# A change to a kernel

A Trainium2 kernel in Tile for eight cores. Each change is traced through the code before it is run; then its result is given, and at the end why.

## The inputs

From the reference program:

~~~python
kernel_name = 'mk_conv_attn_hybrid_d2_conv_nchw256_r4_57004c'
~~~

The reference program's inputs, by name, type and shape, before any split over the cores:

~~~text
x: bfloat16 [8, 64, 56, 56]
L0_conv_weight: bfloat16 [64, 576]
L1_attn_Wq: bfloat16 [64, 64]
L1_attn_bq: bfloat16 [64]
L1_attn_Wk: bfloat16 [64, 64]
L1_attn_bk: bfloat16 [64]
L1_attn_Wv: bfloat16 [64, 64]
L1_attn_bv: bfloat16 [64]
L1_ffn_gate_w: bfloat16 [64, 16]
L1_ffn_gate_b: bfloat16 [16]
L1_ffn_w1: bfloat16 [16, 64, 128]
L1_ffn_w2: bfloat16 [16, 64, 128]
L1_ffn_w3: bfloat16 [16, 128, 64]
~~~

## The kernel

This version passes the check below.

~~~python
import numpy as np
import concourse.bass as bass
from concourse import mybir
BF = mybir.dt.bfloat16
F32 = mybir.dt.float32
FH = mybir.dt.float16
I32 = mybir.dt.int32
U16 = mybir.dt.uint16
AF = mybir.ActivationFunctionType
ALU = mybir.AluOpType
AX = mybir.AxisListType
HW = 3136
NB = 7
QB = 448
NK = 25
TT_ = 112
E = 16
def input_shard_spec():
    return {"x": (("core_a", "core_b", "hbm"), None, None, None)}
def bc(ap, dim, n):
    u = ap.unsqueeze(dim)
    s = list(u.shape)
    s[dim] = n
    return u.broadcast_to(s)
def kernel(tc, ins, outs):
    nc = tc.nc
    V, S, G, P, Y = nc.vector, nc.scalar, nc.gpsimd, nc.tensor, nc.sync
    x = ins["x"][0].rearrange("c h w -> c (h w)")
    out = outs[0]
    ident_np = np.eye(128, dtype=np.float32)
    cent_np = np.zeros((128, 64), np.float32)
    cent_np[:64] = np.eye(64) - 1.0 / 64
    g4_np = np.zeros((128, 128), np.float32)
    for p in range(128):
        for m in range(128):
            if p // 4 == (m % 64) // 2:
                g4_np[p, m] = 0.25
    cf_np = np.concatenate([ident_np, g4_np], axis=1)
    cb_np = np.concatenate([ident_np, cent_np], axis=1)
    st_np = np.zeros((128, 64), np.float32)
    st_np[:64], st_np[64:] = np.eye(64), np.eye(64)
    cb_np = np.concatenate([cb_np, st_np], axis=1)
    cf_d = nc.inline_tensor(cf_np, name="cf_const")
    cb_d = nc.inline_tensor(cb_np, name="cb_const")
    ch_np, CH = consts16()
    ch_d = nc.inline_tensor(ch_np, name="ch_const")
    cr_np = np.zeros((128, 135), np.float32)
    for p in range(112):
        cr_np[p, p % 16:128:16] = 1
        cr_np[p, 128 + p // 16] = 1
    cr_d = nc.inline_tensor(cr_np, name="cr_const")
    from contextlib import ExitStack
    with ExitStack() as st:
        cst = st.enter_context(tc.sbuf_pool(name="cst", bufs=1))
        big = st.enter_context(tc.sbuf_pool(name="big", bufs=1))
        wk = st.enter_context(tc.sbuf_pool(name="wk", bufs=2))
        pS = st.enter_context(tc.psum_pool(name="ps_s", bufs=2))
        pU = st.enter_context(tc.psum_pool(name="ps_u", bufs=1))
        pM = st.enter_context(tc.psum_pool(name="ps_m", bufs=1))
        turn, spare = [0], [False]
        def bank(name):
            turn[0] = (turn[0] + 1) % (4 if spare[0] else 3)
            if turn[0] == 3:
                return pU.tile([128, 512], F32, name=name, tag="U")
            return pM.tile([128, 512], F32, name=name, tag="m%d" % turn[0])
        def bank2(name):
            return pS.tile([128, 2, 512], F32, name=name, tag="sp")
        pst = ExitStack()
        pro = pst.enter_context(tc.sbuf_pool(name="pro", bufs=1))
        x128 = pro.tile([128, 1568], BF, name="x128")
        Y.dma_start(out=x128[:], in_=x.rearrange("c (t f) -> (c t) f", t=2))
        xr = big.tile([128, HW], BF, name="xr")
        cf = cst.tile([128, 256], F32, name="cf")
        G.dma_start(out=cf[:], in_=cf_d[:, :])
        cb = cst.tile([128, 256], BF, name="cb")
        G.dma_start(out=cb[:], in_=cb_d[:, :])
        cw = cst.tile([64, 576], BF, name="cw")
        S.dma_start(out=cw[:], in_=ins["L0_conv_weight"][:, :])
        identf, g4 = cf[:, 0:128], cf[:, 128:256]
        ident, cent = cb[:, 0:128], cb[0:64, 128:192]
        stk = cb[:, 192:256]
        qkv = cst.tile([64, 3, 64], BF, name="qkv")
        for i, n in enumerate(("Wq", "Wk", "Wv")):
            Y.dma_start(out=qkv[:, i, :], in_=ins["L1_attn_" + n][:, :])
        bqv = cst.tile([64, 1], BF, name="bqv")
        Y.dma_start(out=bqv[:], in_=ins["L1_attn_bq"][:].unsqueeze(1))
        S.dma_start(out=xr[0:64, :], in_=x)
        Y.dma_start(out=xr[64:128, :], in_=x)
        warm = cst.tile([128, 512], BF, name="warm")
        V.memset(warm[:], 0.0)
        onesf = cst.tile([128, 1], F32, name="onesf")
        G.memset(onesf[:], 1.0)
        eps5 = cst.tile([128, 1], F32, name="eps5")
        G.memset(eps5[:], 1e-5)
        sq0 = cst.tile([128, 1], F32, name="sq0")
        S.activation(sq0[:], eps5[:], AF.Sqrt)
        xp = pro.tile([128, 58, 58], FH, name="xp")
        G.memset(xp[0:64, 0, :], 0.0)
        G.memset(xp[0:64, 57, :], 0.0)
        G.memset(xp[64:128, 56:58, :], 0.0)
        G.memset(xp[:, :, 0:1], 0.0)
        G.memset(xp[:, :, 57:58], 0.0)
        tT = big.tile([64, HW], FH, name="tT")
        xaug = big.tile([128, NK, 64], FH, name="xaug")
        G.memset(xaug[:, :, 63:64], 1.0)
        kT = big.tile([128, HW], FH, name="kT")
        qT = big.tile([128, HW], FH, name="qT")
        lq = cst.tile([64, 2, 64], FH, name="lq")
        waug = cst.tile([128, 65], F32, name="waug")
        G.memset(waug[:], 0.0)
        ch = cst.tile([128, ch_np.shape[1]], FH, name="ch")
        cr = cst.tile([128, 135], F32, name="cr")
        gw = cst.tile([128, E], BF, name="gw")
        gb = cst.tile([128, E], BF, name="gb")
        wpad = cst.tile([128, 2, E, 256], BF, name="wpad")
        w3d = cst.tile([128, E, 2, 64], BF, name="w3d")
        K = {n: ch[0:p_, o_:o_ + w_] for n, (p_, o_, w_) in CH.items()}
        PEe = mybir.EngineType.PE
        ms = ExitStack()
        ms.enter_context(tc.manual_schedule(engines={PEe, mybir.EngineType.Activation}))
        def heat(n, rhs):
            for _ in range(n):
                P.matmul(wb[:], warm[:, 0:128], rhs, start=True, stop=True)
        bst = cst.tile([128, 4, 6], F32, name="bst")
        for i in range(4):
            V.bn_stats(bst[:, i, :], x128[:, i * 392:(i + 1) * 392])
        mv = cst.tile([128, 2], F32, name="mv")
        V.bn_aggr(mv[:], bst[:].rearrange("p a b -> p (a b)"))
        V.scalar_tensor_tensor(mv[:, 1:2], mv[:, 0:1], mv[:, 0:1], mv[:, 1:2], op0=ALU.mult, op1=ALU.add)
        wb = bank("warm")
        heat(8, warm[:])
        cps = bank("cps")[:].bitcast(BF).rearrange("p (k o) -> p k o", o=64)
        cwv = cw[:].rearrange("o (c t) -> o c t", t=9)
        for kw in range(3):
            P.transpose(cps[0:64, kw, :], cwv[:, :, kw], ident[0:64, 0:64])
            P.transpose(cps[0:64, 3 + kw, :], cwv[:, :, 6 + kw], ident[0:64, 0:64])
            P.transpose(cps[64:128, kw, :], cwv[:, :, 3 + kw], ident[0:64, 0:64])
        gps = bank("gps")
        P.matmul(gps[:, 0:2], g4, mv[:], start=True, stop=True)
        gs = cst.tile([128, 2], F32, name="gs")
        V.tensor_copy(gs[:], gps[:, 0:2])
        gv = cst.tile([128, 4], F32, name="gv")
        V.scalar_tensor_tensor(gv[:, 0:1], gs[:, 0:1], gs[:, 0:1], gs[:, 1:2], op0=ALU.mult, op1=ALU.subtract)
        S.activation(gv[:, 1:2], gv[:, 0:1], AF.Sqrt, bias=eps5[:], scale=-1.0)
        V.reciprocal(gv[:, 2:3], gv[:, 1:2])
        V.scalar_tensor_tensor(gv[:, 3:4], gs[:, 0:1], -1.0, gv[:, 2:3], op0=ALU.mult, op1=ALU.mult)
        cwt = cst.tile([128, 6, 64], BF, name="cwt")
        V.tensor_copy(cwt[0:64, :, :], cps[0:64, 0:6, :])
        V.tensor_copy(cwt[64:128, 0:3, :], cps[64:128, 0:3, :])
        heat(7, xr[:, 0:512])
        xr3 = xr[:].rearrange("p (h w) -> p h w", h=56)
        cuts = [0, 17, 33, 49, 56]
        for s_ in range(4):
            lo, hi = cuts[s_], cuts[s_ + 1]
            V.tensor_scalar(xp[0:64, 1 + lo:1 + hi, 1:57], xr3[0:64, lo:hi], gv[0:64, 2:3], gv[0:64, 3:4], op0=ALU.mult, op1=ALU.add)
            if s_ < 2:
                S.activation(xp[64:128, lo:hi, 1:57], xr3[64:128, lo:hi], AF.Identity, scale=gv[64:128, 2:3], bias=gv[64:128, 3:4])
            else:
                V.tensor_scalar(xp[64:128, lo:hi, 1:57], xr3[64:128, lo:hi], gv[64:128, 2:3], gv[64:128, 3:4], op0=ALU.mult, op1=ALU.add)
        wqa = cst.tile([64, 64], F32, name="wqa")
        wka = cst.tile([64, 64], F32, name="wka")
        wva = cst.tile([64, 64], F32, name="wva")
        for dst, i in ((wqa, 0), (wka, 1), (wva, 2)):
            G.tensor_tensor(dst[:], qkv[:, i, :], qkv[:, i, 63:64].broadcast_to([64, 64]), op=ALU.subtract)
        G.tensor_copy(wqa[:, 63:64], bqv[:])
        wp = pU.tile([128, 512], F32, name="wp", tag="U")
        gm = [cst.tile([64, 64], F32, name=f"gm{i}") for i in range(4)]
        bnd = cst.tile([64, 2], F32, name="bnd")
        g4s = cst.tile([64, 64], F32, name="g4s")
        cv = cst.tile([64, 1], F32, name="cv")
        fl = cst.tile([1, 4], F32, name="fl")
        fli = cst.tile([1, 1], I32, name="fli")
        def bound():
            P.matmul(wp[0:64, 0:64], wqa[:], wka[:], start=True, stop=True)
            P.matmul(wp[0:64, 64:128], qkv[:, 0, :], qkv[:, 1, :], start=True, stop=True)
            P.matmul(wp[0:64, 320:321], qkv[:, 1, :], bqv[:], start=True, stop=True)
            V.tensor_scalar(lq[:], bc(wp[0:64, 0:64], 1, 2), 0.125, None, op0=ALU.mult)
            V.tensor_scalar(gm[0][:], wp[0:64, 64:128], 0.125, None, op0=ALU.mult)
            yield
            for i in range(3):
                P.matmul(wp[0:64, 128 + 64 * i:192 + 64 * i], gm[i][:], gm[i][:], start=True, stop=True)
                V.tensor_copy(gm[i + 1][:], wp[0:64, 128 + 64 * i:192 + 64 * i])
                yield
            V.tensor_tensor(g4s[:], gm[3][:], gm[3][:], op=ALU.mult)
            V.tensor_reduce(bnd[:, 0:1], g4s[:], axis=AX.X, op=ALU.add)
            V.tensor_scalar(cv[:], wp[0:64, 320:321], 0.125, None, op0=ALU.mult)
            V.tensor_tensor(bnd[:, 1:2], cv[:], cv[:], op=ALU.mult)
            yield
            P.matmul(wp[0:1, 322:324], onesf[0:64, :], bnd[:], start=True, stop=True)
            V.tensor_scalar(fl[:, 0:1], wp[0:1, 322:323], 0.0281, None, op0=ALU.is_le)
            V.tensor_scalar(fl[:, 1:2], wp[0:1, 323:324], 5.2, None, op0=ALU.is_le)
            V.tensor_tensor(fl[:, 2:3], fl[:, 0:1], fl[:, 1:2], op=ALU.mult)
            V.tensor_copy(fli[:], fl[:, 2:3])
            yield
            for g in range(2):
                P.matmul(wp[g * 64:(g + 1) * 64, 324:388], wva[:], identf[0:64, 0:64], start=True, stop=True)
            V.tensor_copy(waug[0:63, 0:64], wp[0:63, 324:388])
            V.tensor_copy(waug[64:127, 0:64], wp[64:127, 324:388])
            for g in (63, 127):
                G.dma_start(out=waug[g:g + 1, 0:64], in_=ins["L1_attn_bv"][:].unsqueeze(0))
                Y.dma_start(out=waug[g:g + 1, 64:65], in_=cf[0:1, 0:1])
        bnd_ = bound()
        ngs = [2, 2, 2, 1]
        kks = [[(7 * s_ + i, 128 if 7 * s_ + i < 24 else 64) for i in range(7 if s_ < 3 else 4)] for s_ in range(4)]
        cpt, xct, kpt, vst = {}, {}, {}, {}
        def conv(s_):
            cp = cpt[s_] = bank("cp")
            for k in range(6):
                for g in range(ngs[s_]):
                    b = 2 * s_ + g
                    o = cp[g * 64:(g + 1) * 64, 0:QB]
                    if k < 3:
                        P.matmul(o, cwt[:, k, :], xp[:, 8 * b:8 * b + 8, k:k + 56], start=(k == 0), stop=False)
                    else:
                        P.matmul(o, cwt[0:64, k, :], xp[0:64, 8 * b + 2:8 * b + 10, k - 3:k - 3 + 56], start=False, stop=(k == 5))
            for g in range(ngs[s_]):
                b = 2 * s_ + g
                if g == 0:
                    V.tensor_copy(tT[:, b * QB:(b + 1) * QB], cp[0:64, 0:QB])
                else:
                    S.copy(tT[:, b * QB:(b + 1) * QB], cp[64:128, 0:QB])
        def center(s_):
            xct[s_] = bank("xc")[:, 0:QB].rearrange("p (i c) -> p i c", c=64)
            for i, (k, m) in enumerate(kks[s_]):
                P.matmul(xct[s_][0:m, i, :], xr[0:64, k * 128:k * 128 + m], cent, start=True, stop=False)
                P.matmul(xct[s_][0:m, i, :], tT[:, k * 128:k * 128 + m], cent, start=False, stop=True)
        def spans(s_):
            return [(0, 7, 128)] if s_ < 3 else [(0, 3, 128), (3, 4, 64)]
        def norm_a(s_):
            vst[s_] = wk.tile([128, 3, 7], F32, name="vs")
            sq = wk.tile([128, 7, 64], F32, name="sq")
            for i0, i1, m in spans(s_):
                S.activation(sq[0:m, i0:i1, :], xct[s_][0:m, i0:i1, :], AF.Square)
                V.tensor_reduce(vst[s_][0:m, 0, i0:i1], sq[0:m, i0:i1, :], axis=AX.X, op=ALU.add)
        def norm_b(s_):
            vs = vst[s_]
            for i0, i1, m in spans(s_):
                S.activation(vs[0:m, 1, i0:i1], vs[0:m, 0, i0:i1], AF.Sqrt, bias=eps5[0:m, :], scale=1.0 / 64)
                V.reciprocal(vs[0:m, 2, i0:i1], vs[0:m, 1, i0:i1])
                V.tensor_tensor(xaug[0:m, 7 * s_ + i0:7 * s_ + i1, 0:63], xct[s_][0:m, i0:i1, 0:63],
                                bc(vs[0:m, 2, i0:i1], 2, 63), op=ALU.mult)
        def keys(s_):
            kp = bank2("kp")
            for i, (k, m) in enumerate(kks[s_]):
                for g in range(2):
                    P.matmul(kp[g * 64:(g + 1) * 64, i // 4, (i % 4) * 128:(i % 4) * 128 + m], xaug[0:m, k, :], ident[0:m, 0:m], start=True, stop=True)
            c0 = 896 * s_
            c1 = 512 if s_ < 3 else QB
            V.tensor_copy(kT[:, c0:c0 + c1], kp[:, 0, 0:c1])
            if s_ < 3:
                S.copy(kT[:, c0 + 512:c0 + 896], kp[:, 1, 0:384])
        def query(s_):
            qp = bank2("qp")
            for g in range(ngs[s_]):
                b = 2 * s_ + g
                P.matmul(qp[:, g, 0:QB], lq[:].rearrange('c t d -> c (t d)'), kT[0:64, b * QB:(b + 1) * QB], start=True, stop=True)
                if g == 0:
                    S.copy(qT[:, b * QB:(b + 1) * QB], qp[:, g, 0:QB])
                else:
                    V.tensor_copy(qT[:, b * QB:(b + 1) * QB], qp[:, g, 0:QB])
        def loads():
            G.memset(wpad[64:128, 0, :, :], 0.0)
            wz = G.memset(wpad[0:64, 1, :, :], 0.0)
            with tc.issue_after(getattr(wz, "ins", wz)):
                G.dma_start(out=ch[:], in_=ch_d[:, :])
                G.dma_start(out=cr[:], in_=cr_d[:, :])
            V.tensor_copy(wpad[0:64, 0, 0, 0:256:128], gv[0:64, 2:4])
            V.tensor_copy(wpad[64:128, 1, 0, 0:256:128], gv[64:128, 2:4])
            V.tensor_copy(w3d[:, 0, :, 0], gv[:, 2:4])
            Y.dma_start(out=gw[0:64, :], in_=ins["L1_ffn_gate_w"][:, :])
            Y.dma_start(out=gw[64:128, :], in_=ins["L1_ffn_gate_w"][:, :])
            Y.dma_start(out=gb[:], in_=ins["L1_ffn_gate_b"][:].partition_broadcast(128))
            for g in range(2):
                for j, n in enumerate(("w1", "w2")):
                    Y.dma_start(out=wpad[g * 64:(g + 1) * 64, g, :, j * 128:(j + 1) * 128],
                                in_=ins["L1_ffn_" + n][:, :, :].rearrange("e c h -> c e h"))
            for g in range(2):
                Y.dma_start(out=w3d[:, :, g, :], in_=ins["L1_ffn_w3"][:, :, :].rearrange("e h o -> h e o"))
        nx = lambda: next(bnd_, None)
        conv(0); nx()
        conv(1); nx()
        center(0); norm_a(0); norm_b(0); loads()
        conv(2); nx()
        center(1); norm_a(1); nx()
        keys(0); norm_b(1)
        query(0)
        center(2); norm_a(2); nx()
        conv(3)
        keys(1); norm_b(2)
        query(1); nx()
        center(3); norm_a(3)
        keys(2); norm_b(3)
        S.activation(sq0[0:64, :], vst[3][0:64, 1, 3:4], AF.Exp)
        query(2); nx()
        keys(3)
        query(3)
        safe = nc.values_load(fli[0:1, 0:1], min_val=0, max_val=1)
        ms.close()
        def row_max(k0, m):
            qs = lambda p1: qT[0:p1, bass.ds(k0, m)]
            mx = wk.tile([128, NB], F32, name="mx")
            for b in range(NB):
                rp = bank("rp")[:, 0:QB]
                P.matmul(rp[0:m], qs(64), kT[0:64, b * QB:(b + 1) * QB], start=True, stop=True)
                V.tensor_reduce(mx[0:m, b:b + 1], rp[0:m], axis=AX.X, op=ALU.max)
            nm = wk.tile([128, 128], FH, name="nm")
            V.memset(nm[:], 0.0)
            for c in (63, 127):
                V.tensor_reduce(nm[0:m, c:c + 1], mx[0:m, :], axis=AX.X, op=ALU.max, negate=True)
            rq = bank("rq")
            P.matmul(rq[:, 0:m], nm[0:m, :], ident[0:m, 0:m], start=True, stop=True)
            V.tensor_tensor(qs(128), qs(128), rq[:, 0:m], op=ALU.add)
        with tc.If(safe == 0):
            with tc.For_i(0, 24, 1) as k_:
                row_max(k_ * 128, 128)
            row_max(24 * 128, 64)
        pst.close()
        oall = big.tile([64, HW], BF, name="oall")
        with tc.sbuf_pool(name="ex", bufs=7) as exp_pool, tc.sbuf_pool(name="sbp", bufs=2) as sbp:
            queue, att, live = [], [True], []
            def tick():
                for g in list(queue):
                    try:
                        next(g)
                    except StopIteration:
                        queue.remove(g)
            units = [(b, k) for b in range(NB) for k in range(13)]
            U_, ub_ = {}, {}
            pend = []
            def scores(b, kp_):
                n = 2 if kp_ < 12 else 1
                m = 128 if kp_ < 12 else 64
                sp = bank2("sp")
                for a in range(n):
                    k = 2 * kp_ + a
                    P.matmul(sp[0:m, a, 0:QB], kT[a * 64:(a + 1) * 64, k * 128:k * 128 + m],
                             qT[a * 64:(a + 1) * 64, b * QB:(b + 1) * QB], start=True, stop=True)
                return sp
            def expo(kp_, sp):
                n = 2 if kp_ < 12 else 1
                m = 128 if kp_ < 12 else 64
                pe = exp_pool.tile([128, 2, QB], BF, name="pe")
                S.activation(pe[0:m, 0:n, :], sp[0:m, 0:n, 0:QB], AF.Exp)
                return pe
            def av(b, kp_, pe):
                if kp_ == 0:
                    U_[b] = pU.tile([128, 512], F32, name="U", tag="U")
                n = 2 if kp_ < 12 else 1
                m = 128 if kp_ < 12 else 64
                for a in range(n):
                    k = 2 * kp_ + a
                    P.matmul(U_[b][a * 64:(a + 1) * 64, 0:QB], xaug[0:m, k, :], pe[0:m, a, :],
                             start=(k < 2), stop=(k >= 23))
                if kp_ == 12:
                    ub_[b] = wk.tile([128, QB], F32, name="ub")
                    V.tensor_copy(ub_[b][:], U_[b][:, 0:QB])
                    done(b)
            def post(b, sb, off):
                ub = ub_[b]
                for _ in range(2):
                    yield
                ob = bank("O")
                O = ob[0:TT_, 0:260].rearrange("p (i d) -> p i d", i=4)
                for i in range(4):
                    P.matmul(O[:, i, :], ub[:, i * TT_:(i + 1) * TT_], waug[:], start=True, stop=True)
                tkb = bank("tk")
                for i in range(4):
                    k = 4 * b + i
                    P.matmul(tkb[0:TT_, i * 64:(i + 1) * 64], xr[0:64, k * TT_:(k + 1) * TT_], ident[0:64, 0:64], start=True, stop=False)
                    P.matmul(tkb[0:TT_, i * 64:(i + 1) * 64], tT[:, k * TT_:(k + 1) * TT_], ident[0:64, 0:64], start=False, stop=True)
                rd = wk.tile([TT_, 4], F32, name="rd")
                V.reciprocal(rd[:], O[:, :, 64])
                t2 = wk.tile([TT_, 4, 64], F32, name="t2", bufs=3)
                V.tensor_tensor(t2[:], O[:, :, 0:64], bc(rd[:], 2, 64), op=ALU.mult)
                V.tensor_tensor(t2[:], t2[:], tkb[0:TT_, 0:256].rearrange("p (i c) -> p i c", c=64), op=ALU.add)
                G.tensor_copy(sb["t2b"][:, off:off + 4, :], t2[:])
                st6 = wk.tile([TT_, 4, 6], F32, name="st6")
                mv2 = wk.tile([TT_, 4, 2], F32, name="mv2")
                for i in range(4):
                    V.bn_stats(st6[:, i, :], t2[:, i, :])
                for i in range(4):
                    V.bn_aggr(mv2[:, i, :], st6[:, i, :])
                rs = rsqrt(V, G, wk, mv2[:, :, 1], 1e-5, TT_, 4)
                xf = wk.tile([TT_, 4, 64], F32, name="xf")
                xn = wk.tile([TT_, 4, 2, 64], FH, name="xn")
                for i in range(4):
                    V.tensor_scalar(xf[:, i, :], t2[:, i, :], mv2[:, i, 0:1], rs[:, i:i + 1], op0=ALU.subtract, op1=ALU.mult)
                G.tensor_copy(xn[:, :, 0, :], xf[:])
                G.tensor_tensor(xn[:, :, 1, :], xf[:], xn[:, :, 0, :], op=ALU.subtract)
                for _ in range(7):
                    yield
                xtp = bank("xtp")
                for i in range(4):
                    for g in range(2):
                        P.matmul(xtp[g * 64:(g + 1) * 64, i * TT_:(i + 1) * TT_], xn[:, i, 0, :], ident[0:TT_, 0:TT_], start=True, stop=True)
                V.tensor_copy(sb["xT"][:, off * TT_:(off + 4) * TT_], xtp[:, 0:QB])
                xlp = bank("xlp")
                for i in range(4):
                    P.matmul(xlp[:, i * TT_:(i + 1) * TT_], xn[:, i, :, :].rearrange("p a c -> p (a c)"), ident[0:TT_, 0:TT_], start=True, stop=True)
                for _ in range(2):
                    yield
                xTl = wk.tile([128, QB], FH, name="xTl")
                S.copy(xTl[:], xlp[:, 0:QB])
                for _ in range(2):
                    yield
                lb = bank("lp")
                lp = lb[0:TT_, 0:64].rearrange("p (i e) -> p i e", i=4)
                for i in range(4):
                    P.matmul(lp[:, i, :], xTl[:, i * TT_:(i + 1) * TT_], gw[:], start=True, stop=True)
                lg = wk.tile([TT_, 4, E], F32, name="lg")
                V.tensor_tensor(lg[:], lp, bc(gb[0:TT_, :], 1, 4), op=ALU.add)
                for i in range(4):
                    V.max(sb["m8"][:, off + i, :], lg[:, i, :])
                for i in range(4):
                    V.max_index(sb["mi"][:, off + i, :], sb["m8"][:, off + i, :], lg[:, i, :])
                sb["posts"] += 1
            def experts(sb, nt, q0):
                while sb["posts"] < sb["nb"] or sum(live) > 1:
                    yield
                live.append(1)
                yield
                nch = sb["nch"]
                hc = nch // 2
                fcol = sb["fcol"]
                rcol = sb["rcol"]
                t = lambda nm, sh, dt_=F32: sbp.tile(sh, dt_, name=nm)
                ef = t("ef", [TT_, 2, nt])
                V.tensor_copy(ef[:], sb["mi"][:, :, 0:2].rearrange("p i r -> p r i"))
                dl = t("dl", [TT_, 2, nt])
                V.tensor_tensor(dl[:, 0, :], sb["m8"][:, :, 1], sb["m8"][:, :, 0], op=ALU.subtract)
                oh = t("oh", [TT_, 2, nt, E], FH)
                io16 = K["io64"][0:TT_, 0:E].unsqueeze(1).unsqueeze(1).broadcast_to([TT_, 2, nt, E])
                V.tensor_tensor(oh[:], io16, bc(ef[:], 3, E), op=ALU.is_equal)
                m12 = t("m12", [TT_, nt, E], FH)
                V.tensor_tensor(m12[:], oh[:, 0], oh[:, 1], op=ALU.add)
                for _ in range(3):
                    yield
                S.activation(dl[:, 1, :], dl[:, 0, :], AF.Tanh, scale=0.5)
                d16 = t("d16", [TT_, 2, nt], FH)
                V.tensor_scalar(d16[:, 0, :], dl[:, 1, :], -0.25, 0.25, op0=ALU.mult, op1=ALU.add)
                V.tensor_scalar(d16[:, 1, :], dl[:, 1, :], 0.25, 0.25, op0=ALU.mult, op1=ALU.add)
                cb_ = bank("cnt")
                for i in range(nt):
                    P.matmul(cb_[0:E, 0:1], m12[:, i, :], K["ones"][0:TT_, 0:1], start=(i == 0), stop=(i == nt - 1))
                ct = t("ct", [E, 1])
                V.tensor_copy(ct[:], cb_[0:E, 0:1])
                cc_ = t("cc_", [E, 14])
                V.tensor_scalar(cc_[:], K["th"][0:E, 0:14], ct[:, 0:1], None, op0=ALU.is_lt)
                ce = t("ce", [E, 2])
                V.tensor_reduce(ce[:, 0:1], cc_[:], axis=AX.X, op=ALU.add)
                ceb = t("ceb", [E, 128], FH)
                V.tensor_scalar(ceb[:], K["ones"][0:E, :], ce[:, 0:1], None, op0=ALU.mult)
                for _ in range(2):
                    yield
                rb = bank("rank")
                rp = rb[0:TT_, 0:nt * E]
                m12f = m12[:].rearrange("p i e -> p (i e)")
                P.matmul(rp, K["tri"], m12f, start=True, stop=False, skip_group_check=True)
                for d_ in range(1, nt):
                    P.matmul(rb[0:TT_, d_ * E:nt * E], K["ones"][0:TT_, 0:TT_], m12f[:, 0:(nt - d_) * E], start=False, stop=False, skip_group_check=True)
                P.matmul(rp, ceb[:, 0:TT_], K["su64"][:, 0:nt * E], start=False, stop=True, skip_group_check=True)
                ib = bank("incl")
                P.matmul(ib[0:E, 0:1], K["ui"], ceb[:, 0:1], start=True, stop=True)
                V.tensor_copy(ce[:, 1:2], ib[0:E, 0:1])
                gm_ = t("gm_", [E, 48], FH)
                V.tensor_scalar(gm_[:, 0:nch], K["io64"][0:E, 0:nch], ce[:, 1:2], None, op0=ALU.is_ge)
                tm = t("tm", [TT_, 2, nt, E])
                V.tensor_tensor(tm[:], oh[:], bc(rp.rearrange("p (i e) -> p i e", i=nt), 1, 2), op=ALU.mult)
                pos = t("pos", [TT_, 2, nt])
                V.tensor_reduce(pos[:], tm[:], axis=AX.X, op=ALU.add)
                for _ in range(4):
                    yield
                ib = bank("cnum")
                P.matmul(ib[0:1, 64:64 + nch], K["ones"][0:E, 0:1], gm_[:, 0:nch], start=True, stop=True, skip_group_check=True)
                eid = t("eid", [1, 48], I32)
                V.tensor_scalar(eid[:, 0:nch], ib[0:1, 64:64 + nch], 15.0, 0.0, op0=ALU.min, op1=ALU.max)
                pi = t("pi", [TT_, 3, 2 * nt], I32)
                V.tensor_copy(pi[:, 0, :], pos[:].rearrange("p r i -> p (r i)"))
                V.tensor_scalar(pi[:, 1, :], pi[:, 0, :], 63, None, op0=ALU.bitwise_and)
                V.tensor_scalar(pi[:, 2, :], pi[:, 0, :], 6, None, op0=ALU.arith_shift_right)
                pf = t("pf", [TT_, 2, 2 * nt])
                V.tensor_copy(pf[:], pi[:, 1:3, :])
                ne = 2 * nt
                A = t("A", [TT_, ne, 64], FH)
                for r in range(2):
                    V.tensor_tensor(A[:, r * nt:(r + 1) * nt, :], bc(K["io64"][0:TT_, :], 1, nt), bc(pf[:, 0, r * nt:(r + 1) * nt], 2, 64), op=ALU.is_equal)
                B = t("B", [TT_, ne, 48], FH)
                V.tensor_tensor(B[:, :, 0:nch], bc(K["io64"][0:TT_, 0:nch], 1, ne), bc(pf[:, 1, :], 2, nch), op=ALU.is_equal)
                tk = K["tok"][0:TT_, 0:nt].unsqueeze(1).unsqueeze(3).broadcast_to([TT_, 2, nt, nch])
                G.tensor_tensor(B[:, :, 0:nch].rearrange("p (r i) n -> p r i n", r=2), B[:, :, 0:nch].rearrange("p (r i) n -> p r i n", r=2), tk, op=ALU.mult)
                R = t("R", [TT_, 2, nt, 7])
                V.tensor_tensor(R[:], bc(pos[:], 3, 7), cr[0:TT_, 128:135].unsqueeze(1).unsqueeze(1).broadcast_to([TT_, 2, nt, 7]), op=ALU.mult)
                for _ in range(7):
                    yield
                tb = bank("tokp")
                for j in range(ne):
                    P.matmul(tb[0:64, 0:nch], A[:, j, :], B[:, j, 0:nch], start=(j == 0), stop=(j == ne - 1))
                tks = t("tks", [64, 48], FH)
                V.memset(tks[:, nch:48], 0.0)
                V.tensor_copy(tks[:, 0:nch], tb[0:64, 0:nch])
                for _ in range(2):
                    yield
                fb = bank("fidx")
                fv = fb[:, 0:192].rearrange("p (n a) -> p a n", a=4)
                for a in range(4):
                    P.matmul(fv[:, a, :], K["rep"][:, a * 128:(a + 1) * 128], tks[:], start=True, stop=True)
                fi = t("fi", [128, fcol], U16)
                V.tensor_copy(fi[0:64, :], fb[0:64, 0:fcol])
                V.tensor_copy(fi[64:128, :], fb[64:128, hc * 4:hc * 4 + fcol])
                rbk = bank("ridx")
                P.matmul(rbk[:, 0:ne * 7], cr[0:TT_, 0:128], R[:].rearrange("p r i c -> p (r i c)"), start=True, stop=True)
                ri = t("ri", [128, rcol], U16)
                V.memset(ri[:, nt * 7:rcol], 0)
                V.tensor_copy(ri[0:64, 0:nt * 7], rbk[0:64, 0:nt * 7])
                V.tensor_copy(ri[64:128, 0:nt * 7], rbk[64:128, nt * 7:ne * 7])
                xg = t("xg", [128, fcol * 16], BF)
                for c in range(0, fcol, 60):
                    w = min(60, fcol - c)
                    G.indirect_copy(xg[:, c * 16:(c + w) * 16], sb["xT"][:, :], fi[:, c:c + w], i_know_this_is_slow=True)
                db = bank("dTp")
                P.matmul(db[0:ne, 0:TT_], d16[:].rearrange("p r i -> p (r i)"), ident[0:TT_, 0:TT_], start=True, stop=True)
                dT = t("dT", [ne, TT_], FH)
                V.tensor_copy(dT[:], db[0:ne, 0:TT_])
                for _ in range(6):
                    yield
                ys = t("ys", [128, nch * 64], BF)
                def up(c0, n):
                    if att[0]:
                        hb = bank("h")
                        hv = hb[:].rearrange("p (a n) -> p a n", a=2)
                    else:
                        hv = bank2("h")
                    for c in range(c0, c0 + n):
                        if (c - c0) % 4 == 0:
                            m = min(4, c0 + n - c)
                            _, ev = nc.values_load_multi_w_load_instructions(
                                eid[0:1, c:c + m], engines=[PEe], min_val=0, max_val=15,
                                skip_runtime_bounds_check_because="clamped to [0, 15] by the vector engine when it is written")
                            evs.extend(ev)
                        j = c - c0
                        x0 = (c % hc) * 64
                        for a in range(2):
                            P.matmul(hv[:, a, j * 64:(j + 1) * 64],
                                     wpad[:, c // hc, bass.ds(evs[c], 1), a * 128:(a + 1) * 128].rearrange("p e h -> p (e h)"),
                                     xg[:, x0:x0 + 64], start=True, stop=True)
                        if j % 2 == 1:
                            yield
                    hd.append((hv, c0, n, att[0]))
                def mid():
                    hv, c0, n, tanh = hd.pop(0)
                    w = n * 64
                    h_ = wk.tile([128, 512], BF, name="h_", bufs=5)
                    th = wk.tile([128, 512], BF, name="th")
                    if tanh:
                        S.activation(th[:, 0:w], hv[:, 0, 0:w], AF.Tanh, scale=0.5)
                        u = wk.tile([128, 256], BF, name="u")
                        V.scalar_tensor_tensor(u[:, 0:w], th[:, 0:w], 1.0, hv[:, 0, 0:w], op0=ALU.add, op1=ALU.mult)
                        V.tensor_tensor(h_[:, 0:w], u[:, 0:w], hv[:, 1, 0:w], op=ALU.mult)
                    else:
                        S.activation(th[:, 0:w], hv[:, 0, 0:w], AF.Silu)
                        V.scalar_tensor_tensor(h_[:, 0:w], th[:, 0:w], 2.0, hv[:, 1, 0:w], op0=ALU.mult, op1=ALU.mult)
                    md.append((h_, c0, n))
                def down():
                    yb = bank("yb")
                    first, tot = md[0][1], 0
                    while md and tot + md[0][2] <= 8:
                        h_, c0, n = md.pop(0)
                        for j in range(n):
                            P.matmul(yb[:, tot * 64:(tot + 1) * 64], w3d[:, bass.ds(evs[c0 + j], 1), :, :].rearrange("p e a o -> p (e a o)"),
                                     h_[:, j * 64:(j + 1) * 64], start=True, stop=True)
                            tot += 1
                    if att[0]:
                        V.tensor_copy(ys[:, first * 64:(first + tot) * 64], yb[:, 0:tot * 64])
                    else:
                        S.copy(ys[:, first * 64:(first + tot) * 64], yb[:, 0:tot * 64])
                hd, md, evs = [], [], []
                c0 = 0
                while c0 < nch or hd or md:
                    if md and (sum(m_[2] for m_ in md) > 8 or len(md) > 2 or c0 >= nch and not hd):
                        down()
                    if hd:
                        mid()
                    if c0 < nch:
                        n = min(4 if att[0] else 8, nch - c0)
                        yield from up(c0, n)
                        c0 += n
                    else:
                        yield
                        yield
                yr = t("yr", [128, rcol * 16], BF)
                G.indirect_copy(yr[:], ys[:], ri[:], i_know_this_is_slow=True)
                for _ in range(4):
                    yield
                for h in range(nt // 4):
                    dbb = bank("dB")
                    for i in range(4):
                        k = 4 * h + i
                        P.matmul(dbb[:, i * TT_:(i + 1) * TT_], K["sel%d" % nt][:, k * 128:(k + 1) * 128], dT[:], start=True, stop=True)
                    yd = wk.tile([128, QB], BF, name="yd")
                    V.tensor_tensor(yd[:], yr[:, h * QB:(h + 1) * QB], dbb[:, 0:QB], op=ALU.mult)
                    yield
                    yield
                    fo = bank("fo")
                    P.matmul(fo[0:64, 0:QB], stk, yd[:], start=True, stop=False, skip_group_check=True)
                    for i in range(4):
                        P.matmul(fo[0:64, i * TT_:(i + 1) * TT_], sb["t2b"][:, 4 * h + i, :], ident[0:TT_, 0:TT_], start=False, stop=(i == 3), skip_group_check=True)
                    V.tensor_copy(oall[:, q0 + h * QB:q0 + (h + 1) * QB], fo[0:64, 0:QB])
                    yield
                live.pop()
            sbs, plan = {}, [(0, 1), (1, 2), (3, 2), (5, 1), (6, 1)]
            for b0, nb in plan:
                nt = 4 * nb
                N = nt * TT_
                nch = (2 * N + 16 * 63) // 64
                nch += nch % 2
                sb = dict(nch=nch, fcol=-(-nch * 2 // 3) * 3, rcol=-(-nt * 7 // 3) * 3, nt=nt, b0=b0, nb=nb, posts=0, last=b0 + nb - 1,
                          t2b=sbp.tile([TT_, nt, 64], BF, name="t2b", bufs=4), xT=sbp.tile([128, N], BF, name="xT", bufs=4),
                          m8=sbp.tile([TT_, nt, 8], F32, name="m8", bufs=4), mi=sbp.tile([TT_, nt, 8], mybir.dt.uint32, name="mi", bufs=4))
                for b in range(b0, b0 + nb):
                    sbs[b] = sb
            def pend_av():
                n = 0
                while pend and n < 4 and (n == 0 or pend[0][0] == b0_):
                    b0_ = pend[0][0]
                    av(*pend.pop(0))
                    n += 1
            def done(b):
                sb = sbs[b]
                queue.append(post(b, sb, 4 * (b - sb["b0"])))
                if b == sb["last"]:
                    queue.append(experts(sb, sb["nt"], sb["b0"] * QB))
            with tc.manual_schedule(engines={PEe, mybir.EngineType.Activation}):
                for i in range(0, len(units), 2):
                    cur = [(b, k, scores(b, k)) for b, k in units[i:i + 2]]
                    cur = [(b, k, expo(k, sp)) for b, k, sp in cur]
                    tick()
                    pend_av()
                    pend.extend(cur)
                    tick()
                while pend:
                    pend_av()
                att[0] = False
                spare[0] = True
                while queue:
                    tick()
        every = big.tile([64, 8, HW], BF, name="every")
        with tc.collective(replica_groups=[list(range(8))], shared_outs=[every[:]], sems=1) as cc:
            (recv,) = cc.sems
            cc.remote_dma_broadcast_einops(every[:], oall[:], remote_sem=recv, repeat="R p f -> S p R f")
            cc.wait_inc(recv, 16, acquire=[every[:]])
        ov = out[:, :, :, :].rearrange("b c h w -> c b (h w)")
        Y.dma_start(out=ov[:, 0:4, :], in_=every[:, 0:4, :])
        S.dma_start(out=ov[:, 4:8, :], in_=every[:, 4:8, :])
def consts16():
    parts, table, col = [], {}, 0
    def add(name, arr):
        nonlocal col
        full = np.zeros((128, arr.shape[1]), np.float32)
        full[:arr.shape[0]] = arr
        parts.append(full)
        table[name] = (arr.shape[0], col, arr.shape[1])
        col += arr.shape[1]
    k, m = np.arange(112)[:, None], np.arange(112)[None]
    add("tri", (k < m).astype(np.float32))
    add("ones", np.ones((128, 128), np.float32))
    k, m = np.arange(16)[:, None], np.arange(16)[None]
    add("ui", (k <= m).astype(np.float32))
    add("su64", np.tile(64.0 * (k < m), (1, 8)))
    rep = np.zeros((64, 4, 128), np.float32)
    for a in range(4):
        for q in range(128):
            rep[16 * a + q % 16, a, q] = 1
    add("rep", rep.reshape(64, 512))
    add("io64", np.tile(np.arange(64, dtype=np.float32), (128, 1)))
    add("tok", np.arange(112)[:, None] + 112.0 * np.arange(8)[None])
    add("th", np.tile(64.0 * np.arange(14), (128, 1)))
    for nt in (4, 8):
        sel = np.zeros((2 * nt, nt, 128), np.float32)
        for r in range(2):
            for i in range(nt):
                sel[r * nt + i, i, r * 64:(r + 1) * 64] = 1
        add("sel%d" % nt, sel.reshape(2 * nt, nt * 128))
    return np.concatenate(parts, axis=1), table
def rsqrt(V, G, pool, var, eps, p, n):
    v = pool.tile([p, n], F32, name="rs_v")
    V.tensor_scalar(v[:], var, eps, None, op0=ALU.add)
    hi = pool.tile([p, n], I32, name="rs_i")
    V.tensor_scalar(hi[:], v[:].bitcast(I32), 1, None, op0=ALU.arith_shift_right)
    y = pool.tile([p, n], F32, name="rs_y")
    V.tensor_scalar(y[:].bitcast(I32), hi[:], -1.0, float(0x5F3759DF), op0=ALU.mult, op1=ALU.add)
    w = pool.tile([p, n], F32, name="rs_w")
    G.tensor_scalar(w[:], v[:], -0.5, None, op0=ALU.mult)
    a = pool.tile([p, n], F32, name="rs_a")
    for _ in range(2):
        V.tensor_tensor(a[:], y[:], y[:], op=ALU.mult)
        V.tensor_tensor(a[:], a[:], w[:], op=ALU.mult)
        V.scalar_tensor_tensor(y[:], a[:], 1.5, y[:], op0=ALU.add, op1=ALU.mult)
    return y
~~~

## The check

Each version is built for the chip and then run in the instruction-level simulator with its race detector on. The run must end, and the outputs must be finite and agree with the reference within bounds. A version can fail by a data race, a semaphore race, a deadlock, NaN or inf, wrong values, a read of memory that it has not written, or a refusal by the build. The simulator fills memory that was never written with NaN and refuses most reads of bytes that still belong to an earlier tile. Tile gives a tile its slot at its first write; tiles of one tag take their slots in the order in which the code first writes them, while other ready work may be reordered; a deadlock over slots is found when the kernel is built.

## Change 1, to the kernel above

~~~diff
--- before.py
+++ after.py
@@ -57,12 +57,17 @@
         pS = st.enter_context(tc.psum_pool(name="ps_s", bufs=2))
         pU = st.enter_context(tc.psum_pool(name="ps_u", bufs=1))
         pM = st.enter_context(tc.psum_pool(name="ps_m", bufs=1))
-        turn, spare = [0], [False]
-        def bank(name):
-            turn[0] = (turn[0] + 1) % (4 if spare[0] else 3)
-            if turn[0] == 3:
-                return pU.tile([128, 512], F32, name=name, tag="U")
-            return pM.tile([128, 512], F32, name=name, tag="m%d" % turn[0])
+        free, held = ["m0", "m1", "m2"], {}
+        def bank(name, hold=False):
+            tag = free.pop(0)
+            tl = (pU if tag == "U" else pM).tile([128, 512], F32, name=name, tag=tag)
+            if hold:
+                held[id(tl)] = (tag, tl)
+            else:
+                free.append(tag)
+            return tl
+        def drop(tl):
+            free.append(held.pop(id(tl))[0])
         def bank2(name):
             return pS.tile([128, 2, 512], F32, name=name, tag="sp")
         pst = ExitStack()
@@ -374,33 +379,38 @@
                 V.tensor_tensor(t2[:], O[:, :, 0:64], bc(rd[:], 2, 64), op=ALU.mult)
                 V.tensor_tensor(t2[:], t2[:], tkb[0:TT_, 0:256].rearrange("p (i c) -> p i c", c=64), op=ALU.add)
                 G.tensor_copy(sb["t2b"][:, off:off + 4, :], t2[:])
+                yield
                 st6 = wk.tile([TT_, 4, 6], F32, name="st6")
                 mv2 = wk.tile([TT_, 4, 2], F32, name="mv2")
                 for i in range(4):
                     V.bn_stats(st6[:, i, :], t2[:, i, :])
                 for i in range(4):
                     V.bn_aggr(mv2[:, i, :], st6[:, i, :])
+                yield
                 rs = rsqrt(V, G, wk, mv2[:, :, 1], 1e-5, TT_, 4)
+                yield
                 xf = wk.tile([TT_, 4, 64], F32, name="xf")
                 xn = wk.tile([TT_, 4, 2, 64], FH, name="xn")
-                for i in range(4):
-                    V.tensor_scalar(xf[:, i, :], t2[:, i, :], mv2[:, i, 0:1], rs[:, i:i + 1], op0=ALU.subtract, op1=ALU.mult)
+                V.tensor_tensor(xf[:], t2[:], bc(mv2[:, :, 0], 2, 64), op=ALU.subtract)
+                G.tensor_tensor(xf[:], xf[:], bc(rs[:], 2, 64), op=ALU.mult)
                 G.tensor_copy(xn[:, :, 0, :], xf[:])
                 G.tensor_tensor(xn[:, :, 1, :], xf[:], xn[:, :, 0, :], op=ALU.subtract)
-                for _ in range(7):
+                for _ in range(4):
                     yield
                 xtp = bank("xtp")
                 for i in range(4):
                     for g in range(2):
                         P.matmul(xtp[g * 64:(g + 1) * 64, i * TT_:(i + 1) * TT_], xn[:, i, 0, :], ident[0:TT_, 0:TT_], start=True, stop=True)
                 V.tensor_copy(sb["xT"][:, off * TT_:(off + 4) * TT_], xtp[:, 0:QB])
-                xlp = bank("xlp")
+                while len(free) < 2:
+                    yield
+                xlp = bank("xlp", True)
                 for i in range(4):
                     P.matmul(xlp[:, i * TT_:(i + 1) * TT_], xn[:, i, :, :].rearrange("p a c -> p (a c)"), ident[0:TT_, 0:TT_], start=True, stop=True)
-                for _ in range(2):
-                    yield
+                yield
                 xTl = wk.tile([128, QB], FH, name="xTl")
                 S.copy(xTl[:], xlp[:, 0:QB])
+                drop(xlp)
                 for _ in range(2):
                     yield
                 lb = bank("lp")
@@ -409,8 +419,10 @@
                     P.matmul(lp[:, i, :], xTl[:, i * TT_:(i + 1) * TT_], gw[:], start=True, stop=True)
                 lg = wk.tile([TT_, 4, E], F32, name="lg")
                 V.tensor_tensor(lg[:], lp, bc(gb[0:TT_, :], 1, 4), op=ALU.add)
+                yield
                 for i in range(4):
                     V.max(sb["m8"][:, off + i, :], lg[:, i, :])
+                yield
                 for i in range(4):
                     V.max_index(sb["mi"][:, off + i, :], sb["m8"][:, off + i, :], lg[:, i, :])
                 sb["posts"] += 1
@@ -433,7 +445,7 @@
                 V.tensor_tensor(oh[:], io16, bc(ef[:], 3, E), op=ALU.is_equal)
                 m12 = t("m12", [TT_, nt, E], FH)
                 V.tensor_tensor(m12[:], oh[:, 0], oh[:, 1], op=ALU.add)
-                for _ in range(3):
+                for _ in range(2):
                     yield
                 S.activation(dl[:, 1, :], dl[:, 0, :], AF.Tanh, scale=0.5)
                 d16 = t("d16", [TT_, 2, nt], FH)
@@ -442,6 +454,7 @@
                 cb_ = bank("cnt")
                 for i in range(nt):
                     P.matmul(cb_[0:E, 0:1], m12[:, i, :], K["ones"][0:TT_, 0:1], start=(i == 0), stop=(i == nt - 1))
+                yield
                 ct = t("ct", [E, 1])
                 V.tensor_copy(ct[:], cb_[0:E, 0:1])
                 cc_ = t("cc_", [E, 14])
@@ -452,7 +465,9 @@
                 V.tensor_scalar(ceb[:], K["ones"][0:E, :], ce[:, 0:1], None, op0=ALU.mult)
                 for _ in range(2):
                     yield
-                rb = bank("rank")
+                while len(free) < 2:
+                    yield
+                rb = bank("rank", True)
                 rp = rb[0:TT_, 0:nt * E]
                 m12f = m12[:].rearrange("p i e -> p (i e)")
                 P.matmul(rp, K["tri"], m12f, start=True, stop=False, skip_group_check=True)
@@ -464,12 +479,13 @@
                 V.tensor_copy(ce[:, 1:2], ib[0:E, 0:1])
                 gm_ = t("gm_", [E, 48], FH)
                 V.tensor_scalar(gm_[:, 0:nch], K["io64"][0:E, 0:nch], ce[:, 1:2], None, op0=ALU.is_ge)
+                yield
                 tm = t("tm", [TT_, 2, nt, E])
                 V.tensor_tensor(tm[:], oh[:], bc(rp.rearrange("p (i e) -> p i e", i=nt), 1, 2), op=ALU.mult)
+                drop(rb)
                 pos = t("pos", [TT_, 2, nt])
                 V.tensor_reduce(pos[:], tm[:], axis=AX.X, op=ALU.add)
-                for _ in range(4):
-                    yield
+                yield
                 ib = bank("cnum")
                 P.matmul(ib[0:1, 64:64 + nch], K["ones"][0:E, 0:1], gm_[:, 0:nch], start=True, stop=True, skip_group_check=True)
                 eid = t("eid", [1, 48], I32)
@@ -481,16 +497,20 @@
                 pf = t("pf", [TT_, 2, 2 * nt])
                 V.tensor_copy(pf[:], pi[:, 1:3, :])
                 ne = 2 * nt
+                yield
                 A = t("A", [TT_, ne, 64], FH)
                 for r in range(2):
+                    if r:
+                        yield
                     V.tensor_tensor(A[:, r * nt:(r + 1) * nt, :], bc(K["io64"][0:TT_, :], 1, nt), bc(pf[:, 0, r * nt:(r + 1) * nt], 2, 64), op=ALU.is_equal)
+                yield
                 B = t("B", [TT_, ne, 48], FH)
                 V.tensor_tensor(B[:, :, 0:nch], bc(K["io64"][0:TT_, 0:nch], 1, ne), bc(pf[:, 1, :], 2, nch), op=ALU.is_equal)
                 tk = K["tok"][0:TT_, 0:nt].unsqueeze(1).unsqueeze(3).broadcast_to([TT_, 2, nt, nch])
                 G.tensor_tensor(B[:, :, 0:nch].rearrange("p (r i) n -> p r i n", r=2), B[:, :, 0:nch].rearrange("p (r i) n -> p r i n", r=2), tk, op=ALU.mult)
                 R = t("R", [TT_, 2, nt, 7])
                 V.tensor_tensor(R[:], bc(pos[:], 3, 7), cr[0:TT_, 128:135].unsqueeze(1).unsqueeze(1).broadcast_to([TT_, 2, nt, 7]), op=ALU.mult)
-                for _ in range(7):
+                for _ in range(4):
                     yield
                 tb = bank("tokp")
                 for j in range(ne):
@@ -526,10 +546,12 @@
                 ys = t("ys", [128, nch * 64], BF)
                 def up(c0, n):
                     if att[0]:
-                        hb = bank("h")
+                        while len(free) < 2:
+                            yield
+                        hb = bank("h", True)
                         hv = hb[:].rearrange("p (a n) -> p a n", a=2)
                     else:
-                        hv = bank2("h")
+                        hb = hv = bank2("h")
                     for c in range(c0, c0 + n):
                         if (c - c0) % 4 == 0:
                             m = min(4, c0 + n - c)
@@ -545,9 +567,9 @@
                                      xg[:, x0:x0 + 64], start=True, stop=True)
                         if j % 2 == 1:
                             yield
-                    hd.append((hv, c0, n, att[0]))
+                    hd.append((hv, c0, n, id(hb) in held, hb))
                 def mid():
-                    hv, c0, n, tanh = hd.pop(0)
+                    hv, c0, n, tanh, hb = hd.pop(0)
                     w = n * 64
                     h_ = wk.tile([128, 512], BF, name="h_", bufs=5)
                     th = wk.tile([128, 512], BF, name="th")
@@ -556,6 +578,7 @@
                         u = wk.tile([128, 256], BF, name="u")
                         V.scalar_tensor_tensor(u[:, 0:w], th[:, 0:w], 1.0, hv[:, 0, 0:w], op0=ALU.add, op1=ALU.mult)
                         V.tensor_tensor(h_[:, 0:w], u[:, 0:w], hv[:, 1, 0:w], op=ALU.mult)
+                        drop(hb)
                     else:
                         S.activation(th[:, 0:w], hv[:, 0, 0:w], AF.Silu)
                         V.scalar_tensor_tensor(h_[:, 0:w], th[:, 0:w], 2.0, hv[:, 1, 0:w], op0=ALU.mult, op1=ALU.mult)
@@ -640,7 +663,7 @@
                 while pend:
                     pend_av()
                 att[0] = False
-                spare[0] = True
+                free.insert(0, "U")
                 while queue:
                     tick()
         every = big.tile([64, 8, HW], BF, name="every")
~~~

### Trace

1. The hunks in order.
- `bank` becomes a list `free = ["m0","m1","m2"]` with `held`; `drop` returns a tag. It touches PSUM tags m0-m2 and U.
- `post`: extra `yield`s; `xf` becomes a V subtract and a G multiply with broadcasts; `xlp` is held across one yield; `lg`, `m8`, `mi` are spread out.
- `experts`: a yield inside `cnt`, `rank` held, yields around `A`, `B`, `pos`.
- `up`/`mid`: `h` is held in the attention phase, and the tuple in `hd` carries `hb`.
- Tail: `free.insert(0, "U")` replaces `spare`.

2. Allocator without holds. `free.pop(0)` then `free.append(tag)` gives m0, m1, m2, m0. The former sequence was m1, m2, m0. This is a relabelling with the same period, so `warm`, `cps`, `gps`, the `cp`/`xc` banks and `row_max` reuse a tag at the same distance as before. PSUM stays 4 (`sp`) + 1 (`U`) + 3 = 8 banks.

3. Can `free.pop(0)` meet an empty list? Every hold is preceded by `while len(free) < 2: yield` with no yield between test and pop, so at least one tag remains after it. Plain calls put their tag back at once. The list never empties.

4. Can the waits spin for ever? A spinning generator must need a holder that itself spins. `post` holds only `xlp`, over one yield, then `drop(xlp)`. `experts` holds `rank` over one yield, and only the plain `incl` is requested meanwhile. With `h`, the loop runs `if hd: mid()`, which drops, before the next `up`. No holder waits while holding, so every tag comes back.

5. The `held` key. `held[id(tl)] = (tag, tl)` keeps the object alive, so ids cannot be recycled. `up` appends `id(hb) in held`: true for a bank tile, false for `hb = hv = bank2("h")`. `mid` calls `drop(hb)` only in the tanh branch, which is exactly the held case. If `att[0]` turns False during an `up`, the tanh branch still runs and still drops. Its result (tanh(x/2)+1)·x equals 2·silu(x), the same as the other branch.

6. Starvation. An expert drops and retakes `h` in one step, so two experts inside `up` could keep `post` waiting at `xlp`. Would three posts stall and let `xtp` of the third wait for the `xn` slot (`bufs=2`) of the first? Ticks decide. There are 91 units in 46 iterations, two ticks each. Last unit of b=0 is 12, popped in iteration 7, so post(0) starts at tick 15. The other starts are 27, 41, 53, 67, 79, and 92 after the loop.

7. One post from start s: O/tk at s+2, stats s+3, rsqrt s+4, `xf` s+5, `xtp` and `xlp` s+9, `xTl` s+10, `lp` s+12, `max` s+13, end s+14. One expert from T: `cnt` T+3, `rank` T+6, drop T+7, `cnum` T+8, `A` T+9 and T+10, `B` T+11, `tokp` T+15, `fidx` T+17, first `up` T+23.

8. Expert 0: T=29, `nch`=30, ups from 52 to 66, last drop at 67, end near 78. Expert 1: post(2) ends at 55, T=55, `rank` at 61 with only expert 0's `h` held, so two are free. Post(3) reaches `xlp` at 62; in queue order expert 1 drops `rank` first, leaving two free. Expert 1's ups begin at 78, after expert 0's. Post(4) needs `xlp` at 76 with nothing held.

9. Expert 2: T=81, `rank` at 87 beside expert 1's `h`; dropped at 88 before post(5), which sits later in the queue and takes `xlp` at 88. Expert 2's ups start near 104, past expert 1's last chunk near 100. From tick 92 four tags circulate and `h` uses `bank2`. No two experts are in `up` together, so the stall of step 6 does not occur; posts overlap by two or three ticks, inside `bufs=2` and `t2`'s 3.

10. One free tag. At ticks 62-63 and 88-89 two tags are held, so consecutive plain banks share the remaining tag. Requests there are `cnum`, and possibly `yb`. `cnum` is read by `V.tensor_scalar(eid...)`, which needs nothing later on PE. Vector is not in `manual_schedule(engines={PEe, ...Activation})`, so this read can run while PE waits for the slot.

11. `cnt` is not held although a yield now separates its matmuls from `V.tensor_copy(ct[:], cb_[0:E, 0:1])`. Could a reuse of the tag on PE come before that reader in code order and deadlock? The reader depends only on the earlier `cnt` matmuls and on a `ct` slot (`bufs=2`, at most two live experts). It is a Vector instruction and may be reordered ahead. The new tile's write waits for the old tile's release, so the bytes are not overwritten. It closes.

12. Readers on Activation, which is kept in code order, would be the dangerous ones. They include `S.copy(xTl[:], xlp...)` and `S.activation(th..., hv...)`. Both tiles are held until after those lines, so no later PE write of that tag is emitted before them. `drop(rb)` follows the `tm` read, and `drop(hb)` follows the second Vector read of `hv`.

13. New `xf`. `bc(mv2[:, :, 0], 2, 64)` is [112,4,64] with a zero last step, and `bc(rs[:], 2, 64)` likewise; `rs` is the `rs_y` tile written in full by `rsqrt`. The G multiply is in place over identical addresses, fp32 in SBUF, so the PSUM prohibition for GpSimd in the Trainium skill is not touched. (t2-mean)·rs is the same formula. Each Q7 core owns its own 16 partitions, and the instructions that follow use the same partitions.

14. Long-lived tiles. `t2b`, `xT`, `m8`, `mi` have `bufs=4` for five blocks. Block 4's first write is at tick 94, when expert 0's last reads (about 77) are already emitted. `sbp` tiles with 2 buffers: expert 2 starts at 81 after expert 0 ends; expert 3 waits on `sum(live) > 1` until expert 1 ends, near 114. `h_` has 5 buffers and one expert at a time in the up phase.

15. `free.insert(0, "U")` comes after `while pend: pend_av()`, so no later `U_` tile is first written. The last `U` is read by `V.tensor_copy(ub_[b][:], U_[b][:, 0:QB])`, which depends only on earlier PE work. A held tag is unaffected by the insert.

16. Weighing. No data is read before its writer: `posts` is still raised after `max_index`, and `indirect_copy` still follows all posts of a block. The riskiest new access is the unheld `cnt` read across a yield, closed by its being a freely scheduled Vector copy. The next is `xlp` starvation, closed by the tick counts of steps 8 and 9. The forecast is that the version passes.

Verdict before the run: it passes the check (chance of passing: 87 in 100).

### Result

The version passed the check.

## Why change 1 passed

A near version deadlocked:

~~~text
concourse.bass_interp.DeadlockException: Deadlock detected!
Tile ri_2605 (needed by I-2606, InstMemset from kernel.py::522) is waiting for a slot of tag 'ri' (without tag= or offset=, a tile's tag is its name) of pool 'sbp' (bufs=2); all of that tag's slots are held by ri_1236, ri_1917.
Tile tks_3053 (needed by I-3054, InstMemset from kernel.py::508) is waiting for a slot of tag 'tks' (without tag= or offset=, a tile's tag is its name) of pool 'sbp' (bufs=2); all of that tag's slots are held by tks_1863, tks_2554.
Tile cnum_1664 (needed by I-1665, InstMatmult from kernel.py::479) is waiting for a slot of tag 'm2' of pool 'ps_m' (bufs=1); all of that tag's slots are held by h_1623.
[cut]
~~~

From that version to this one (the hunks that bear on the fault; 4 others are left out):

~~~diff
--- before.py
+++ after.py
@@ -58,10 +58,15 @@
         pU = st.enter_context(tc.psum_pool(name="ps_u", bufs=1))
         pM = st.enter_context(tc.psum_pool(name="ps_m", bufs=1))
-        turn, spare = [0], [False]
-        def bank(name):
-            turn[0] = (turn[0] + 1) % (4 if spare[0] else 3)
-            if turn[0] == 3:
-                return pU.tile([128, 512], F32, name=name, tag="U")
-            return pM.tile([128, 512], F32, name=name, tag="m%d" % turn[0])
+        free, held = ["m0", "m1", "m2"], {}
+        def bank(name, hold=False):
+            tag = free.pop(0)
+            tl = (pU if tag == "U" else pM).tile([128, 512], F32, name=name, tag=tag)
+            if hold:
+                held[id(tl)] = (tag, tl)
+            else:
+                free.append(tag)
+            return tl
+        def drop(tl):
+            free.append(held.pop(id(tl))[0])
         def bank2(name):
             return pS.tile([128, 2, 512], F32, name=name, tag="sp")
@@ -536,8 +547,10 @@
                 def up(c0, n):
                     if att[0]:
-                        hb = bank("h")
+                        while len(free) < 2:
+                            yield
+                        hb = bank("h", True)
                         hv = hb[:].rearrange("p (a n) -> p a n", a=2)
                     else:
-                        hv = bank2("h")
+                        hb = hv = bank2("h")
                     for c in range(c0, c0 + n):
                         if (c - c0) % 4 == 0:
@@ -555,7 +568,7 @@
                         if j % 2 == 1:
                             yield
-                    hd.append((hv, c0, n, att[0]))
+                    hd.append((hv, c0, n, id(hb) in held, hb))
                 def mid():
-                    hv, c0, n, tanh = hd.pop(0)
+                    hv, c0, n, tanh, hb = hd.pop(0)
                     w = n * 64
                     h_ = wk.tile([128, 512], BF, name="h_", bufs=5)
@@ -566,4 +579,5 @@
                         V.scalar_tensor_tensor(u[:, 0:w], th[:, 0:w], 1.0, hv[:, 0, 0:w], op0=ALU.add, op1=ALU.mult)
                         V.tensor_tensor(h_[:, 0:w], u[:, 0:w], hv[:, 1, 0:w], op=ALU.mult)
+                        drop(hb)
                     else:
                         S.activation(th[:, 0:w], hv[:, 0, 0:w], AF.Silu)
@@ -650,5 +664,5 @@
                     pend_av()
                 att[0] = False
-                spare[0] = True
+                free.insert(0, "U")
                 while queue:
                     tick()
~~~

The easiest place to break is an `h` bank whose reader is emitted ticks after its first matmul. The message shows it: `cnum_1664` waits for `m2`, held by `h_1623`.

With the near version's fixed rotation, recounting ticks gives the likely pair: expert 0 takes `h` at tick 62, post(3) then takes `xtp` and `xlp`, and expert 1's `cnum` at 63 is the third request after it, so it gets the same tag. The `h` readers come in `mid()` at 64. Before them the next iteration emits `scores` and `expo`.

`tc.manual_schedule(engines={PEe, mybir.EngineType.Activation})` keeps both engines in code order. So `cnum` waits for `h` to be released, the `Tanh` on `h` stands behind `expo`, `expo` needs `scores`, and `scores` stand behind `cnum` on PE. The `ri` and `tks` waits are likely consequences; the message is cut.

`hb = bank("h", True)` now keeps the tag out of `free` until `drop(hb)` follows the last read in `mid`, so `cnum` takes another bank. In the original kernel, tick spacing protected the same rotation: `cnum` came at 64, the first request after the `h` of 63.

The deciding rule is code order on the scheduled engines, from the code, with the slots from the message.

On a chip. No chip run of this version is shown, and a pass in the simulator leaves that open.

The trace in hindsight. The forecast was right. Step 12 decided it: Activation readers are the dangerous ones, and the `xlp` and `h` tiles stay held until after them. It does not spell out the chain through `expo`.

Step 10, "At ticks 62-63 and 88-89 two tags are held", starts late: `h` and `rank` are held from 61 and 87, where `incl` takes the one free tag. Its "possibly `yb`" is also off: `down()` runs at neither 62 nor 88, since `md` then holds two entries of 4. Step 14, "near 114", recounts to 116. Step 9's "two or three ticks" does not fit every pair: posts 1 and 2, and posts 3 and 4, share a single tick. Step 12's list leaves out two Activation readers of the tail, `S.copy(ys...)` on `yb` and the `Silu` line on an `sp` tile; neither tile is held, but each is read before its tag is asked for again. None changes the finding.

The pass settles the doubts of steps 4, 6 and 11 about spinning, starvation and the unheld `cnt`.

To carry over. When yields are added between a PSUM tile's first write and its reader on an engine kept in code order, count the requests of that tag emitted between them. A reuse placed before the reader can block the engine on which the reader depends.
